# A change to a kernel

A Trainium2 kernel in Tile. Each change is traced through the code before it is run; then its result is given, and at the end why.

## The inputs

From the reference program:

~~~python
kernel_name = 'mk_perceiver_d2_seqx_r4_81c5ff'
~~~

The reference program's inputs, by name, type and shape:

~~~text
x: float32 [16, 64, 256]
ctx_1024: float32 [16, 1601, 256]
mask_BxS2_if0: int32 [16, 1601]
L0_xattn_Wk: float32 [256, 256]
L0_xattn_bk: float32 [256]
L0_xattn_Wv: float32 [256, 256]
L0_xattn_bv: float32 [256]
L0_xattn_Wq: float32 [256, 256]
L0_xattn_bq: float32 [256]
L0_xattn_Woff: float32 [80, 256]
L0_xattn_boff: float32 [80]
L0_xattn_Wo: float32 [256, 256]
L0_xattn_bo: float32 [256]
L0_attn_Wq: float32 [256, 256]
L0_attn_bq: float32 [256]
L0_attn_Wk: float32 [256, 256]
L0_attn_bk: float32 [256]
L0_attn_Wv: float32 [256, 256]
L0_attn_bv: float32 [256]
L0_attn_Wo: float32 [256, 256]
L0_attn_bo: float32 [256]
L0_attn_layerscale: float32 [256]
L0_ffn_router_scale: float32 [256]
L0_ffn_router_w: float32 [256, 8]
L0_ffn_gating_w: float32 [8, 2, 512, 256]
L0_ffn_linear_w: float32 [8, 512, 256]
L0_ffn_per_expert_scale: float32 [8]
L1_xattn_Wq: float32 [256, 1024]
L1_xattn_Wk: float32 [256, 1024]
L1_xattn_Wv: float32 [256, 1024]
L1_xattn_Wk_ip: float32 [256, 1024]
L1_xattn_Wv_ip: float32 [256, 1024]
L1_xattn_Wo: float32 [1024, 256]
L1_xattn_bo: float32 [256]
L1_attn_in_proj_w: float32 [512, 256]
L1_attn_conv_w: float32 [256, 4]
L1_attn_conv_b: float32 [256]
L1_attn_x_proj_w: float32 [33, 256]
L1_attn_A_log: float32 [256, 16]
L1_attn_D_param: float32 [256]
L1_attn_out_proj_w: float32 [256, 256]
L1_ffn_router_w: float32 [32, 256]
L1_ffn_router_bias: float32 [32]
L1_ffn_gate_w: float32 [32, 128, 256]
L1_ffn_up_w: float32 [32, 128, 256]
L1_ffn_down_w: float32 [32, 256, 128]
L1_ffn_sgate_w: float32 [512, 256]
L1_ffn_sup_w: float32 [512, 256]
L1_ffn_sdown_w: float32 [256, 512]
~~~

## The kernel

This version passes the check below. Parts that the changes do not touch are left out, as marked.

~~~python
import math
from contextlib import ExitStack
import concourse.bass as bass
import concourse.tile as tile
from concourse import mybir
from concourse._compat import with_exitstack
from concourse.masks import make_identity
F32 = mybir.dt.float32
I32 = mybir.dt.int32
AF = mybir.ActivationFunctionType
ALU = mybir.AluOpType
AX = mybir.AxisListType
PSUM = bass.MemoryType.PSUM
DRAM = bass.MemoryType.DRAM
P = 128
B, S, D = 16, 64, 256
M = 1601
KC = D // P
H0, NK, HD0 = 16, 5, 16
NS = H0 * NK
LEFT = -NK // 2
HU = 4
RP = 2
E0, HID0, TOP0 = 8, 512, 2
H1, HD1, INNER, TEXT = 16, 64, 1024, 77
IMG = M - TEXT
NHP = H1 // 2
CM = IMG // P
CR = IMG - CM * P
NCH = CM + 1
NB = NCH // 4
NST, NCONV = 16, 4
E1, HID1, TOP1, HS1 = 32, 128, 4, 512
NPAIR = B * S // P
NG = 4
TG = NPAIR // NG
TOK = TG * P
LN_EPS = 1e-5
BIAS_A = [("bkv", 512), ("bq", 256), ("boff", NS), ("bo", 256), ("abqkv", 768), ("abo", 256),
          ("als", 256), ("pes", E0), ("xbo", 256)]
@with_exitstack
def perceiver_kernel(ctx: ExitStack, tc: tile.TileContext, a: dict, out: bass.AP):
    nc = tc.nc
    def mk(pool, shape, tag, dtype=F32, bufs=None):
        return pool.tile(list(shape), dtype, tag=tag, name=tag, bufs=bufs)
    const = ctx.enter_context(tc.tile_pool(name="const", bufs=1))
    small = ctx.enter_context(tc.tile_pool(name="small", bufs=3))
    dram = ctx.enter_context(tc.tile_pool(name="dram", bufs=1, space=DRAM))
    ident = mk(const, [P, P], "ident")
    make_identity(nc, ident)
    x4 = mk(const, [P, NPAIR, D], "x4")
    def copy(i, o, x):
        if i % 2:
            nc.scalar.copy(o, x)
        else:
            nc.vector.tensor_copy(o, x)
    def mm(o, pairs):
        for i, (l, r) in enumerate(pairs):
            nc.tensor.matmul(o, lhsT=l, rhs=r, start=i == 0, stop=i == len(pairs) - 1)
    def layer_norm(pairs, tag):
        n = len(pairs)
        mv = mk(small, [P, n, 2], f"mv{n}")
        for i, (x, _) in enumerate(pairs):
            st = mk(small, [P, 6], "bst", bufs=4)
            nc.vector.bn_stats(st, x)
# ... lines 66 to 70 left out
        nc.vector.reciprocal(rs, sd)
        for i, (x, o) in enumerate(pairs):
            nc.vector.tensor_scalar(o, x, mv[:, i, 0:1], rs[:, i : i + 1], ALU.subtract, ALU.mult)
    def ranks(pool, l, n, tri, k, tag):
# ... lines 75 to 86 left out
    def softmax_rows(l, n, tag):
        mx = mk(small, [P, 1], f"smx{tag}")
        nc.vector.tensor_reduce(mx, l, AX.X, ALU.max, negate=True)
        p = mk(small, [P, n], f"smp{tag}")
        sm = mk(small, [P, 1], f"sms{tag}")
        nc.scalar.activation(p, l, AF.Exp, bias=mx, accum_out=sm)
        nc.vector.reciprocal(sm, sm)
        nc.vector.tensor_scalar(p, p, sm, None, ALU.mult)
        return p
    def lower(pool, n, tag):
        t = mk(pool, [P, n, n], tag)
        nc.gpsimd.memset(t, 1.0)
        nc.gpsimd.affine_select(out=t, in_=t, pattern=[[1, n], [-1, n]], compare_op=ALU.is_gt,
                                fill=0.0, base=0, channel_multiplier=0)
        return t
    kp = "(k p) n -> p k n"
    psc = ctx.enter_context(tc.tile_pool(name="psc", bufs=4, space=PSUM))
    pmm = ctx.enter_context(tc.tile_pool(name="pmm", bufs=4, space=PSUM))
    def bank():
        return mk(pmm, [P, 512], "mm")
    def big():
        return mk(psc, [P, 512], "st")
    def transposes(blocks, ncol=P):
        rows = blocks[0].shape[0]
        t = bank().rearrange("p (i n) -> p i n", n=P)
        for i, b in enumerate(blocks):
            nc.tensor.transpose(t[:ncol, i, :rows], b, ident[:rows, :rows])
        return t
    def load(pool, tag, src, shape, bufs=None):
        t = mk(pool, shape, tag, bufs=bufs)
        nc.sync.dma_start(out=t, in_=src)
        return t
    def normed(tiles, tag, pool):
        xn = mk(pool, [P, len(tiles), D], tag + "n", bufs=1)
        layer_norm([(x4[:, j, :], xn[:, i, :]) for i, j in enumerate(tiles)], tag)
        return xn
    def turned(xn, n, tag, pool):
        xt = mk(pool, [P, KC, n * P], tag + "t", bufs=1)
        for i in range(0, n, 2):
            m = min(2, n - i)
            tp = transposes([xn[:, i + t, k * P : (k + 1) * P] for k in range(KC) for t in range(m)])
            nc.scalar.copy(
                xt[:, :, i * P : (i + m) * P].rearrange("p k (t n) -> p k t n", n=P),
                tp[:, : KC * m, :].rearrange("p (k t) n -> p k t n", t=m),
            )
        return xt
    def biases(pool, tag, names, src):
        at, i0, o = 0, None, {}
        for name, n in BIAS_A:
            if name in names:
                i0 = at if i0 is None else i0
                o[name] = (at - i0, n)
                i1 = at + n
            at += n
        t = mk(pool, [P, i1 - i0], tag, bufs=1)
        nc.sync.dma_start(out=t, in_=src[i0:i1].unsqueeze(0).to_broadcast([P, i1 - i0]))
        return {k: t[:, a0 : a0 + n] for k, (a0, n) in o.items()}
    def run(z, n=1):
        for _ in range(n):
            next(z, None)
    def drain(z):
        for _ in z:
            pass
    def chain(gens):
        for z in gens:
            yield from z() if callable(z) else z
    att = []
    for t in range(TG):
        z = mk(const, [P, P], f"att{t}")
        nc.gpsimd.memset(z, 0.0)
        att.append(z)
    qbds = [mk(const, [P, NHP, 2, 2, S], f"qbd{i}") for i in range(2)]
    pts = [mk(const, [P, NCH, P], f"pt{i}") for i in range(2)]
    tri0 = lower(const, E0, "tri0")
    rws = mk(const, [P, KC, E0], "rws")
    rsc = mk(const, [P, KC], "rsc")
    sx = ctx.enter_context(ExitStack())
    xw = sx.enter_context(tc.tile_pool(name="xw", bufs=1))
    tables = [mk(dram, [H0 * M, 4 * HD0], f"tab{j}") for j in range(NPAIR)]
    ktd = mk(dram, [B, P, NHP, TEXT], "ktd")
    vtd = mk(dram, [B * TEXT, INNER], "vtd")
    cvs = {}
    sgp = ExitStack()
    tc.swap_default_side()
    gp = sgp.enter_context(tc.tile_pool(name="gp", bufs=2))
    tc.swap_default_side()
    skv = ExitStack()
    kvp = skv.enter_context(tc.tile_pool(name="kvp", bufs=2))
    wkv = load(kvp, "wkv", a["wkvT"].rearrange(kp, p=P), [P, KC, 512], 1)
    nc.scalar.dma_start(out=x4, in_=a["x"].rearrange("(t p) d -> p t d", p=P))
    mi = mk(gp, [B, M], "g", I32, bufs=4)
    nc.scalar.dma_start(out=mi, in_=a["mask"])
    bias = biases(gp, "brow", ("bkv", "bq", "boff"), a["bias_a"])
    wq = load(kvp, "wq", a["wqT"].rearrange(kp, p=P), [P, KC, D], 1)
    woff = load(kvp, "woff", a["woffT"].rearrange(kp, p=P), [P, KC, NS], 1)
    bqc = load(kvp, "bqc", a["bq"].rearrange("(k p) -> p k", p=P), [P, KC], 1)
    qp = mk(gp, [P, NPAIR, D], "qp", bufs=1)
    wt = mk(gp, [P, NPAIR, NS, 2], "wt", bufs=1)
    ix = mk(gp, [P, NPAIR, NS], "ix", I32, bufs=1)
    qb = mk(gp, [P, NPAIR, H0], "qb", bufs=1)
    mk1 = lambda n, tag, dt=F32: mk(kvp, [P, n], tag, dt, bufs=1)
    ones = mk(kvp, [B, S], "ones", bufs=1)
    nc.gpsimd.memset(ones, 1.0)
    qi, hi = mk1(NS, "qi", I32), mk1(NS, "hi", I32)
    for j in range(2):
        r = slice(j * S, (j + 1) * S)
        nc.gpsimd.iota(qi[r].rearrange("p (h k) -> p h k", h=H0), [[0, H0], [1, NK]], base=LEFT, channel_multiplier=1)
        nc.gpsimd.iota(hi[r].rearrange("p (h k) -> p h k", h=H0), [[M, H0], [0, NK]], base=j * M * H0, channel_multiplier=0)
    lt, sgn, la, nla, il, zl = (mk1(NPAIR, n) for n in ("lt", "sgn", "la", "nla", "il", "zl"))
    qref, hbase = mk1(NS, "qref"), mk1(NS, "hbase")
    def lengths():
        mf = mk(gp, [B, M], "g", bufs=4)
        nc.vector.tensor_copy(mf, mi)
        ln = mk(kvp, [B, 1], "ln", bufs=1)
        nc.vector.tensor_reduce(ln, mf, AX.X, ALU.add)
        nc.vector.tensor_scalar(ln, ln, -1.0, float(M - 1), ALU.mult, ALU.add)
        dg = mk(kvp, [B, B], "dg", bufs=1)
        nc.vector.tensor_scalar(dg, ident[:B, :B], ln, None, ALU.mult)
        nc.vector.tensor_copy(qref, qi)
        nc.vector.tensor_copy(hbase, hi)
        yield
        pl = bank()
        dge = dg.rearrange("p (j two) -> p two j", two=2)
        for j in range(2):
            nc.tensor.matmul(pl[j * S : (j + 1) * S, :NPAIR], lhsT=ones, rhs=dge[:, j, :], start=True, stop=True)
        nc.vector.tensor_copy(lt, pl[:, :NPAIR])
        nc.vector.tensor_scalar(sgn, lt, 0.0, -2.0, ALU.is_lt, ALU.mult)
        nc.vector.tensor_scalar(sgn, sgn, 1.0, None, ALU.add)
        nc.vector.tensor_tensor(la, lt, sgn, ALU.mult)
        nc.vector.tensor_scalar(nla, la, -1.0, None, ALU.mult)
        nc.vector.reciprocal(il, la)
        nc.vector.tensor_scalar(zl, il, 0.0, None, ALU.mult)
        yield
    def samples(g):
        t0 = g * TG
        xn = normed(range(t0, t0 + TG), "s", kvp)
        yield
        xt = turned(xn, TG, "s", kvp)
        yield
        for t in range(TG):
            pq = bank()
            mm(pq[:, :D], [(xt[:, k, t * P : (t + 1) * P], wq[:, k, :]) for k in range(KC)])
            nc.vector.tensor_tensor(qp[:, t0 + t, :], pq[:, :D], bias["bq"], ALU.add)
        qt = mk(kvp, [P, KC, TOK], "qt", bufs=1)
        for e in range(KC):
            pq = bank()
            mm(pq[:, :TOK], [(wq[:, k, e * P : (e + 1) * P], xt[:, k, :]) for k in range(KC)])
            nc.vector.tensor_scalar(qt[:, e, :], pq[:, :TOK], bqc[:, e : e + 1], None, ALU.add)
        yield
        x_ = mk(kvp, [P, TG, NS], "x_", bufs=1)
        u = mk(kvp, [P, TG, NS], "u_", bufs=1)
        ui = mk(kvp, [P, TG, NS], "ui", I32, bufs=1)
        for t in range(TG):
            j = t0 + t
            c = slice(j, j + 1)
            po = bank()
            mm(po[:, :NS], [(qt[:, e, t * P : (t + 1) * P], woff[:, e, :]) for e in range(KC)])
            xs, us = x_[:, t, :], u[:, t, :]
            nc.vector.tensor_tensor(xs, po[:, :NS], bias["boff"], ALU.add)
            nc.vector.tensor_tensor(xs, xs, qref, ALU.add)
            nc.vector.tensor_scalar(xs, xs, sgn[:, c], None, ALU.mult)
            nc.vector.tensor_scalar(ui[:, t, :], xs, il[:, c], None, ALU.mult)
            nc.vector.tensor_copy(us, ui[:, t, :])
            nc.vector.scalar_tensor_tensor(xs, us, nla[:, c], xs, ALU.mult, ALU.add)
            nc.vector.tensor_scalar(us, xs, 0.0, la[:, c], ALU.is_lt, ALU.mult)
            nc.vector.tensor_tensor(xs, xs, us, ALU.add)
            nc.vector.tensor_scalar(xs, xs, sgn[:, c], 1.0 / (M - 1), ALU.mult, ALU.mult)
        nc.vector.tensor_scalar(x_, x_, 2.0, -1.0, ALU.mult, ALU.add)
        nc.vector.tensor_scalar(x_, x_, 1.0, float(M), ALU.add, ALU.mult)
        nc.vector.tensor_scalar(x_, x_, -1.0, 0.5, ALU.add, ALU.mult)
        f0 = mk(kvp, [P, TG, NS], "f0", bufs=1)
        nc.vector.tensor_copy(ui, x_)
        nc.vector.tensor_copy(f0, ui)
        nc.vector.tensor_tensor(u, f0, x_, ALU.is_gt)
        nc.vector.tensor_tensor(f0, f0, u, ALU.subtract)
        nc.vector.tensor_scalar(f0, f0, 0.0, float(M - 2), ALU.max, ALU.min)
        nc.vector.tensor_tensor(x_, x_, f0, ALU.subtract)
        wg_ = wt[:, t0 : t0 + TG]
        for c in range(2):
            if c:
                nc.vector.tensor_scalar(x_, x_, -1.0, None, ALU.add)
            nc.vector.tensor_scalar(u, x_, -1.0, 1.0, ALU.mult, ALU.add)
            nc.vector.scalar_tensor_tensor(u, x_, 1.0, u, ALU.add, ALU.min)
            nc.vector.tensor_scalar(wg_[:, :, :, c], u, 0.0, None, ALU.max)
        for t in range(TG):
            j = t0 + t
            nc.vector.tensor_scalar(wt[:, j], wt[:, j], zl[:, j : j + 1], None, ALU.add)
            nc.vector.tensor_tensor(f0[:, t, :], f0[:, t, :], hbase, ALU.add)
        nc.vector.tensor_scalar(ix[:, t0 : t0 + TG, :], f0, float(2 * HD0), None, ALU.mult)
        for t in range(TG):
            y = mk(gp, [P, D], "pr", bufs=1)
            nc.vector.tensor_tensor(
                y.rearrange("p (h d) -> p h d", d=HD0), qp[:, t0 + t, :].rearrange("p (h d) -> p h d", d=HD0),
                bias["bkv"].rearrange("p (h e) -> p h e", h=H0)[:, :, :HD0], ALU.mult,
            )
            nc.vector.tensor_reduce(qb[:, t0 + t, :], y.rearrange("p (h d) -> p h d", d=HD0), AX.X, ALU.add)
        yield
    def keys_values():
        held = None
        def project(b, m0, w, r, cxt):
            tab = tables[b // 2].rearrange("n e -> (n e)").rearrange("(b h m e) -> b h m e", b=2, h=H0, e=2 * HD0)
            kv = mk(kvp, [P, H0, RP, 2 * HD0], "kv", bufs=2)
            for i in range(r):
                pk = big()
                mm(pk[:w], [(cxt[:, k * r + i, :w], wkv[:, k, :]) for k in range(KC)])
                nc.scalar.copy(kv[:w, :, i, :], pk[:w].rearrange("p (h e) -> p h e", h=H0))
            nc.scalar.dma_start(
                out=tab[b % 2, :, m0 : m0 + w * r, :].rearrange("h (p r) e -> p h (r e)", r=r),
                in_=kv[:w, :, :r, :].rearrange("p h r e -> p h (r e)"),
            )
        for b in range(B):
            for m0 in range(0, M, RP * P):
                w = min(P, M - m0)
                r = RP if w == P else 1
                cx = mk(kvp, [P, RP, D], "cx", bufs=3)
                nc.sync.dma_start(
                    out=cx[:w, :r, :], in_=a["ctx"][b, m0 : m0 + w * r, :].rearrange("(p r) d -> p r d", r=r)
                )
                tp = transposes([cx[:w, i, k * P : (k + 1) * P] for k in range(KC) for i in range(r)])
                cxt = mk(kvp, [P, KC * RP, P], "cxt")
                nc.scalar.copy(cxt[:, : KC * r, :w], tp[:, : KC * r, :w])
                if held:
                    project(*held)
                held = (b, m0, w, r, cxt)
                yield
        project(*held)
        yield
    units = [(j, h0) for j in range(NPAIR) for h0 in range(0, H0, HU)]
    gts = {}
    def gather(i):
        j, h0 = units[i]
        gt = gts[i] = mk(gp, [P, HU, NK * 2, 2 * HD0], "g", bufs=4)
        gf = gt.rearrange("p h j e -> p (h j e)")
        for s in range(HU * NK):
            nc.gpsimd.indirect_dma_start(
                out=gf[:, s * 4 * HD0 : (s + 1) * 4 * HD0],
                out_offset=None,
                in_=tables[j],
                in_offset=bass.IndirectOffsetOnAxis(ap=ix[:, j, h0 * NK + s : h0 * NK + s + 1], axis=1),
            )
    def attend(i):
        j, h0 = units[i]
        if j not in cvs:
            cvs[j] = mk(const, [P, D], "cv", bufs=4)
        cv = cvs[j]
        n = HU * NK
        hs = slice(h0, h0 + HU)
        gt = gts.pop(i)
        w = wt[:, j, h0 * NK : h0 * NK + n, :].rearrange("p (h k) c -> p h (k c)", k=NK)
        q = qp[:, j, h0 * HD0 : (h0 + HU) * HD0].rearrange("p (h d) -> p h d", d=HD0)
        sh = [P, HU, 2 * NK, HD0]
        pr = mk(gp, sh, "pr", bufs=1)
        nc.vector.tensor_tensor(pr, gt[:, :, :, :HD0], q.unsqueeze(2).to_broadcast(sh), ALU.mult)
        s2 = mk(gp, [P, HU, 2 * NK], "s2")
        nc.vector.tensor_reduce(s2, pr, AX.X, ALU.add)
# ... lines 342 to 347 left out
        nc.vector.tensor_tensor(sc, sc, mx.unsqueeze(2).to_broadcast([P, HU, NK]), ALU.subtract)
        nc.scalar.activation(sc, sc, AF.Exp, scale=0.5 / math.sqrt(HD0))
        yield
        nc.vector.tensor_reduce(mx, sc, AX.X, ALU.add)
# ... lines 352 to 355 left out
            s2.rearrange("p h (k c) -> p h k c", c=2),
            w.rearrange("p h (k c) -> p h k c", c=2),
            sc.unsqueeze(3).to_broadcast([P, HU, NK, 2]),
            ALU.mult,
        )
        nc.vector.tensor_tensor(pr, gt[:, :, :, HD0:], s2.unsqueeze(3).to_broadcast(sh), ALU.mult)
        c4 = cv[:, h0 * HD0 : (h0 + HU) * HD0].rearrange("p (h d) -> p h d", d=HD0)
        nc.vector.tensor_reduce(c4, pr.rearrange("p h j d -> p h d j"), AX.X, ALU.add)
        nc.vector.tensor_reduce(mx, s2, AX.X, ALU.add)
        vb = mk(gp, [P, HU, HD0], "vb")
        nc.vector.tensor_tensor(
            vb, bias["bkv"].rearrange("p (h e) -> p h e", h=H0)[:, h0 : h0 + HU, HD0:],
            mx.unsqueeze(2).to_broadcast([P, HU, HD0]), ALU.mult,
        )
        nc.vector.tensor_tensor(c4, c4, vb, ALU.add)
        if i + 4 < len(units):
            gather(i + 4)
        yield
    def texts(tp_):
        rows = B * TEXT
        nt = (rows + P - 1) // P
        tx = mk(tp_, [P, nt, D], "tx")
        for b in range(B):
            r = b * TEXT
            while r < (b + 1) * TEXT:
                e = min((b + 1) * TEXT, (r // P + 1) * P)
                nc.gpsimd.dma_start(
                    out=tx[r % P : r % P + e - r, r // P, :], in_=a["ctx"][b, r - b * TEXT : e - b * TEXT, :]
                )
                r = e
        wvt = load(tp_, "wvt", a["xwv"].rearrange(kp, p=P), [P, KC, INNER])
        wks = [load(tp_, "kts", a["xwkT"][h * 512 : (h + 1) * 512, :].rearrange("(c p) d -> p c d", p=P), [P, 4, D], 2)
               for h in range(2)]
        wkt = mk(tp_, [P, KC, INNER], "wkt")
        tt = mk(tp_, [P, KC, rows], "tt")
        yield
        for h in range(2):
            for k in range(KC):
                tp = transposes([wks[h][:, c, k * P : (k + 1) * P] for c in range(4)])
                nc.scalar.copy(wkt[:, k, h * 512 : (h + 1) * 512], tp.rearrange("p i n -> p (i n)"))
            yield
        for c in range(nt):
            w = min(P, rows - c * P)
            tp = transposes([tx[:w, c, k * P : (k + 1) * P] for k in range(KC)])
            nc.scalar.copy(tt[:, :, c * P : c * P + w], tp[:, :KC, :w])
            if c % 2:
                yield
        n4 = 4 * TEXT
        for q in range(B // 4):
            for hp in range(NHP):
                if hp % 4 == 0:
                    kt = mk(tp_, [P, 4, n4], "kts", bufs=2)
                pk = bank()
                mm(pk[:, :n4], [(wkt[:, k, hp * P : (hp + 1) * P], tt[:, k, q * n4 : (q + 1) * n4]) for k in range(KC)])
                nc.scalar.copy(kt[:, hp % 4, :], pk[:, :n4])
                if hp % 4 == 3:
                    for i in range(4):
                        nc.sync.dma_start(out=ktd[q * 4 + i, :, hp - 3 : hp + 1, :], in_=kt[:, :, i * TEXT : (i + 1) * TEXT])
                if hp % 2:
                    yield
        for c in range(nt):
            w = min(P, rows - c * P)
            v = mk(tp_, [P, INNER], "vtw", bufs=2)
            for h in range(2):
                pv = bank()
                mm(pv[:w], [(tt[:, k, c * P : c * P + w], wvt[:, k, h * 512 : (h + 1) * 512]) for k in range(KC)])
                nc.scalar.copy(v[:w, h * 512 : (h + 1) * 512], pv[:w])
            nc.sync.dma_start(out=vtd[c * P : c * P + w, :], in_=v[:w])
            yield
    def middle(g, lp):
        tiles = range(g * TG, (g + 1) * TG)
        xg = x4[:, g * TG : (g + 1) * TG, :]
        def wload(src, shape):
            return load(lp, "w", src, shape, 4)
        bs = biases(lp, "lbias", ("bo", "abqkv", "abo", "als", "pes"), a["bias_a"])
        wo = wload(a["woT"].rearrange(kp, p=P), [P, KC, D])
        aw2 = [wload(a["awqkvT"].rearrange(kp, p=P)[:, :, c0 : c0 + n], [P, KC, n]) for c0, n in ((0, 2 * D), (2 * D, D))]
        awo = wload(a["awoT"].rearrange(kp, p=P), [P, KC, D])
        cts = []
        for t in range(TG):
            cv = cvs.pop(g * TG + t)
            tp = transposes([cv[:, k * P : (k + 1) * P] for k in range(KC)])
            ct = mk(lp, [P, KC, P], "ct")
            nc.scalar.copy(ct, tp[:, :KC, :])
            cts.append(ct)
        yield
        for t in range(TG):
            po = bank()
            mm(po[:, :D], [(cts[t][:, k, :], wo[:, k, :]) for k in range(KC)])
            xs = xg[:, t, :]
            nc.vector.tensor_tensor(xs, xs, bs["bo"], ALU.add)
            nc.vector.tensor_tensor(xs, po[:, :D], xs, ALU.add)
        xn = normed(tiles, "x", lp)
        yield
        xt = turned(xn, TG, "x", lp)
        yield
        qkv = mk(lp, [P, TG, 3 * D], "qkv", bufs=1)
        for t in range(TG):
            cols = slice(t * P, (t + 1) * P)
            for i, (c0, n) in enumerate(((0, 2 * D), (2 * D, D))):
                pq = bank()
                mm(pq[:, :n], [(xt[:, k, cols], aw2[i][:, k, :]) for k in range(KC)])
                nc.vector.tensor_tensor(qkv[:, t, c0 : c0 + n], pq[:, :n], bs["abqkv"][:, c0 : c0 + n], ALU.add)
            yield
# ... lines 460 to 463 left out
        for t in range(TG):
            tp = transposes([qk[2 * t + i][:, k * P : (k + 1) * P] for i in range(2) for k in range(KC)])
            qkt = mk(lp, [P, 4, P], "qkt")
            nc.scalar.copy(qkt, tp)
            qkts.append(qkt)
        yield
        for t in range(TG):
            ps = bank()
            mm(ps[:, :P], [(qkts[t][:, 2 + k, :], qkts[t][:, k, :]) for k in range(KC)])
            for j in range(2):
                r = slice(j * S, (j + 1) * S)
# ... lines 475 to 479 left out
        for t in range(TG):
# ... lines 481 to 487 left out
            ot = mk(lp, [P, KC, P], "ct")
            nc.scalar.copy(ot.rearrange("p k n -> p (k n)"), pv[:, : KC * P])
            ots.append(ot)
        yield
        for t in range(TG):
            pp = bank()
            mm(pp[:, :D], [(ots[t][:, e, :], awo[:, e, :]) for e in range(KC)])
            y = mk(lp, [P, D], "y")
            nc.vector.tensor_tensor(y, pp[:, :D], bs["abo"], ALU.add)
            nc.vector.tensor_tensor(y, y, bs["als"], ALU.mult)
            nc.vector.tensor_tensor(xg[:, t, :], xg[:, t, :], y, ALU.add)
        xn = normed(tiles, "x", lp)
        yield
        xt = turned(xn, TG, "x", lp)
        ss = mk(lp, [P, TG], "ss")
        for t in range(TG):
            y = mk(lp, [P, D], "y")
            nc.scalar.activation(y, xn[:, t, :], AF.Square, accum_out=ss[:, t : t + 1])
        nc.vector.tensor_scalar(ss, ss, 1.0 / D, 1e-6, ALU.mult, ALU.add)
        nc.scalar.activation(ss, ss, AF.Sqrt)
# ... lines 508 to 510 left out
        for t in range(TG):
            pr = bank()
            mm(pr[:, :E0], [(xt[:, k, t * P : (t + 1) * P], rws[:, k, :]) for k in range(KC)])
            l = mk(lp, [P, E0], "lg")
            nc.vector.tensor_scalar(l, pr[:, :E0], ss[:, t : t + 1], 1.0 / math.sqrt(D), ALU.mult, ALU.mult)
# ... lines 516 to 527 left out
        nh = HID0 // 2
        held = None
        def second(e, act, lin):
            po = bank().rearrange("p (t d) -> p t d", t=TG)
            for t in range(TG):
                mm(po[:, t, :], [(act[:, c, t * P : (t + 1) * P], lin[:, c, :]) for c in range(HID0 // P)])
                nc.vector.scalar_tensor_tensor(
                    xg[:, t, :], po[:, t, :], cw[:, t, e : e + 1], xg[:, t, :], ALU.mult, ALU.add
                )
# ... lines 537 to 558 left out
    class Cross:
        def __init__(self, xc):
            self.xc = xc
            self.n = 0
            self.cn, self.ctx, self.kt, self.vt, self.ptt = {}, {}, {}, {}, {}
            self.qf, self.yt, self.w, self.ot, self.os = {}, {}, {}, {}, {}
            self.xn, self.pe = {}, {}
        def loads(self, b):
            if b >= B:
                return
            cn = self.cn[b] = mk(self.xc, [P, NCH, D + 1], "cn", bufs=2)
            nc.gpsimd.memset(cn[:, :, D:], 1.0)
            nc.sync.dma_start(
                out=cn[:, :CM, :D], in_=a["ctx"][b, TEXT : TEXT + CM * P, :].rearrange("(p c) d -> p c d", c=CM)
            )
            nc.sync.dma_start(out=cn[:CR, CM, :D], in_=a["ctx"][b, TEXT + CM * P :, :])
        def text_loads(self, b):
            if b >= B:
                return
            self.kt[b] = load(self.xp, "kt", ktd[b], [P, NHP, TEXT], 1)
            vt = self.vt[b] = mk(self.xp, [P, INNER], "vt", bufs=2)
            nc.sync.dma_start(out=vt[:TEXT], in_=vtd[b * TEXT : (b + 1) * TEXT, :])
        def weights(self, b, h):
            if b < B:
                self.w[b, h] = load(xw, "wk", a["xwkiT"][h * 512 : (h + 1) * 512, :].rearrange("(c p) d -> p c d", p=P), [P, 4, D], 2)
        def turn(self, b):
# ... lines 585 to 589 left out
            for k in range(KC):
# ... lines 591 to 599 left out
                nc.scalar.copy(ct[:, k, IMG:], ct[:, k, : NCH * P - IMG])
        def queries(self, t, part):
            if t >= NPAIR:
                return
# ... lines 604 to 635 left out
        def text_turn(self, b, h):
            if b >= B:
                return
            if h == 0:
                self.ptt[b] = mk(self.xp, [P, NHP, P], "ptt", bufs=2)
            pe = self.pe.pop((b, h))
            tp = transposes([pe[:, i, :] for i in range(4)], TEXT)
            nc.scalar.copy(self.ptt[b][:TEXT, h * 4 : h * 4 + 4, :], tp[:TEXT])
        def fold(self, n):
            if n >= B * NHP:
                return
            b, hp = divmod(n, NHP)
            w = self.w[b, hp // 4]
            rhs = qbds[b // 2 % 2][:, hp, b % 2].rearrange("p h q -> p (h q)")
            pf = bank()
            for k in range(KC):
                nc.tensor.matmul(pf[:, k * P : (k + 1) * P], lhsT=w[:, hp % 4, k * P : (k + 1) * P], rhs=rhs,
                                 start=True, stop=True)
            qf = self.qf[n] = mk(self.xp, [P, KC, P], "qf", bufs=2)
            nc.scalar.copy(qf.rearrange("p c n -> p (c n)"), pf[:, : KC * P])
        def out(self, n):
# ... lines 657 to 669 left out
            nc.scalar.copy(self.yt[t][:, hp, bb, :], py[:, :S])
        def project(self, t):
            if t < 0:
                return
            yt = self.yt.pop(t)
            po = bank()
            for q4 in range(2):
                w = load(xw, "wq", a["xwo"][q4 * 512 : (q4 + 1) * 512, :].rearrange("(c p) d -> p c d", p=P), [P, 4, D], 2)
                for c in range(4):
                    nc.tensor.matmul(
                        po[:, :D], lhsT=yt[:, q4 * 4 + c].rearrange("p b q -> p (b q)"), rhs=w[:, c, :],
                        start=q4 + c == 0, stop=q4 * 4 + c == NHP - 1,
                    )
            xs = x4[:, t, :]
            nc.vector.tensor_tensor(xs, xs, xbo, ALU.add)
            nc.vector.tensor_tensor(xs, po[:, :D], xs, ALU.add)
        def product(self, n, part, po):
            b = n // NHP
            pt, cn = pts[n % 2], self.cn[b]
            for c in range(part * 4, part * 4 + 4):
                w = P if c < CM else CR
                nc.tensor.matmul(po, lhsT=pt[:w, c, :], rhs=cn[:w, c, :], start=c == 0, stop=c == NCH - 1)
        def turn_out(self, n):
            if n < 0:
                return
            os_ = self.os.pop(n)
            tp = transposes([os_[:, k * P : (k + 1) * P] for k in range(KC)])
            ot = self.ot[n] = mk(self.xp, [P, KC, P], "ot", bufs=2)
            nc.scalar.copy(ot, tp[:, :KC, :])
# ... lines 699 to 802 left out
    NR = 2 * NST + 1
    NS2 = TOK // S
    rows_d = [mk(dram, [NR, TOK], f"rows{g}") for g in range(NG)]
    class Ssm:
        def __init__(self, mp):
            self.mp = mp
            self.w_in = load(mp, "w_in", a["minT"].rearrange(kp, p=P), [P, KC, 2 * D])
            self.w_xp = load(mp, "w_xp", a["mxpT"].rearrange(kp, p=P), [P, KC, NR])
            self.w_out = load(mp, "w_out", a["moutT"].rearrange(kp, p=P), [P, KC, D])
            self.cw = load(mp, "cw", a["mconv"].rearrange(kp, p=P), [P, KC, NCONV])
            self.cb = load(mp, "cb", a["mconvb"].rearrange("(k p) -> p k", p=P), [P, KC])
            self.dp = load(mp, "dp", a["mD"].rearrange("(k p) -> p k", p=P), [P, KC])
            self.al = load(mp, "al", a["mA"].rearrange(kp, p=P), [P, KC, NST])
        def begin(self):
            nc.scalar.activation(self.al, self.al, AF.Exp)
            nc.vector.tensor_scalar(self.al, self.al, -1.0, None, ALU.mult)
            yield
        def group(self, g):
# ... lines 821 to 852 left out
            def spread(r0, n, tag, bufs):
                t = mk(mp, [P, n, TOK], tag, bufs=bufs)
                nc.sync.dma_start(out=t, in_=rows_d[g][r0 : r0 + n, :].unsqueeze(0).to_broadcast([P, n, TOK]))
                return t
# ... lines 857 to 872 left out
            nc.vector.scalar_tensor_tensor(q_, q_, 1.0, e_, ALU.add, ALU.mult)
            nc.vector.tensor_scalar(dt, dt, 0.0, None, ALU.max)
            nc.vector.scalar_tensor_tensor(dt, q_, 2.0, dt, ALU.mult, ALU.add)
            yield
            dx = mk(mp, sh, "dx")
            y = mk(mp, sh, "ys")
            nc.vector.tensor_tensor(dx, xc, dt.unsqueeze(1).to_broadcast(sh), ALU.mult)
            for c in range(KC):
                nc.vector.tensor_scalar(y[:, c, :], xc[:, c, :], dp[:, c : c + 1], None, ALU.mult)
            def decay(n):
                da = mk(mp, sh, "da", bufs=2)
                for c in range(KC):
                    nc.scalar.activation(da[:, c, :], dt, AF.Exp, scale=al[:, c, n : n + 1])
                nc.gpsimd.memset(da.rearrange("p c (b s) -> p (c b) s", s=S)[:, :, 0:1], 0.0)
                return da
            da = decay(0)
            yield
            for n in range(NST):
                i = n - n % 2
                pb, pc = bc[i]
                nxt = decay(n + 1) if n + 1 < NST else None
                db = mk(mp, sh, "db", bufs=2)
                nc.vector.tensor_tensor(db, dx, pb[:, n % 2, :].unsqueeze(1).to_broadcast(sh), ALU.mult)
# ... lines 896 to 902 left out
                nc.gpsimd.tensor_tensor(y, y, hc, ALU.add)
                if n % 2 and i + 4 < NST:
                    bc[i + 4] = (spread(i + 4, 2, "pb", 2), spread(NST + i + 4, 2, "pc", 2))
                da = nxt
# ... lines 907 to 909 left out
            for t in range(TG):
                po = bank()
                mm(po[:, :D], [(y[:, c, t * P : (t + 1) * P], w_out[:, c, :]) for c in range(KC)])
                nc.vector.tensor_tensor(x4[:, g * TG + t, :], po[:, :D], x4[:, g * TG + t, :], ALU.add)
            yield
    def mixture(tiles, ep, side):
        nt, t0 = len(tiles), tiles[0]
        nn = nt * P
        xn = normed(tiles, "f", ep)
        xt = turned(xn, nt, "f", ep)
        gw = mk(ep, [P, nt, E1], "gw", bufs=2)
        def router(t):
            pr = bank()
            mm(pr[:, :E1], [(xt[:, k, t * P : (t + 1) * P], rw[:, k, :]) for k in range(KC)])
            l = mk(ep, [P, E1], "lg1", bufs=2)
            nc.vector.tensor_tensor(l, pr[:, :E1], rb, ALU.add)
# ... lines 926 to 934 left out
        def second(e, act, wd):
            for i in range(0, nt, 2):
                po = bank().rearrange("p (t d) -> p t d", t=2)
                for t in range(2):
                    mm(po[:, t, :], [(act[:, (i + t) * P : (i + t + 1) * P], wd)])
                if e < 0:
                    xs = x4[:, t0 + i : t0 + i + 2, :]
                    nc.vector.tensor_tensor(xs, po, xs, ALU.add)
                else:
                    for t in range(2):
                        xs = x4[:, t0 + i + t, :]
                        nc.vector.scalar_tensor_tensor(xs, po[:, t, :], gw[:, i + t, e : e + 1], xs, ALU.mult, ALU.add)
        held = None
        for e in range(-(HS1 // P), E1):
            wg = mk(ep, [P, KC, 2, HID1], "wg", bufs=4)
            wd = mk(ep, [P, D], "wd", bufs=5)
            if e < 0:
                c = e + HS1 // P
                for k in range(KC):
                    nc.sync.dma_start(out=wg[:, k], in_=a["sguT"][k * P : (k + 1) * P, :, c * P : (c + 1) * P])
                nc.sync.dma_start(out=wd, in_=a["sdownT"][c * P : (c + 1) * P, :])
            else:
                nc.sync.dma_start(out=wg, in_=a["guT"][e].rearrange("(k p) i h -> p k i h", p=P))
                nc.sync.dma_start(out=wd, in_=a["down1T"][e])
            pg, pu = big()[:, :nn], big()[:, :nn]
            mm(pg, [(wg[:, k, 0, :], xt[:, k, :]) for k in range(KC)])
            mm(pu, [(wg[:, k, 1, :], xt[:, k, :]) for k in range(KC)])
            if held:
                second(*held)
            act = mk(ep, [P, nn], "act", bufs=3)
            sl = mk(ep, [P, nn], "sl", bufs=2)
            nc.scalar.activation(sl, pg, AF.Silu)
            nc.vector.tensor_tensor(act, sl, pu, ALU.mult)
            if e < 0:
                router(e + HS1 // P)
            held = (e, act, wd)
            if side is not None:
                next(side, None)
        second(*held)
        nc.sync.dma_start(
            out=out[t0 * P : (t0 + nt) * P, :].rearrange("(t p) d -> p t d", p=P), in_=x4[:, t0 : t0 + nt, :]
        )
    ET = mybir.EngineType
    with tc.manual_schedule(engines={ET.PE, ET.DVE, ET.Activation}):
        for z in qbds:
            nc.gpsimd.memset(z, 0.0)
        for z in pts:
            nc.gpsimd.memset(z[:, CM, :], 0.0)
        nc.sync.dma_start(out=rsc, in_=a["rscale"].rearrange("(k p) -> p k", p=P))
        nc.sync.dma_start(out=rws, in_=a["router0"].rearrange(kp, p=P))
        xbo = biases(const, "xbo", ("xbo",), a["bias_a"])["xbo"]
        kv = keys_values()
        stx = ExitStack()
        tpp = stx.enter_context(tc.tile_pool(name="tpp", bufs=1))
        early = chain([lengths()] + [samples(g) for g in range(NG)])
        text = texts(tpp)
        s = 0
        attends = chain([(lambda i=i: attend(i)) for i in range(len(units))])
        done = 0
        def attend_to(n):
            nonlocal done
            while done < 2 * n:
                next(attends, None)
                done += 1
        mids = None
        for s in range(B * 7 + 1):
            run(kv)
            if s >= 1:
                run(early)
            if s == 14:
                for i in range(4):
                    gather(i)
            if s >= 18:
                run(text)
            if s == 78:
                drain(text)
                stx.close()
                tc.swap_default_side()
                slp = ExitStack()
                lp = slp.enter_context(tc.tile_pool(name="lp", bufs=2))
                tc.swap_default_side()
                for k in range(KC):
                    nc.vector.tensor_scalar(rws[:, k, :], rws[:, k, :], rsc[:, k : k + 1], None, ALU.mult)
            if s >= 26:
                n2 = (s - 26) * 2 // 5
                while done < min(n2, 2 * 16):
                    next(attends, None)
                    done += 1
            if done >= 2 * 8 and s > 78:
                if mids is None:
                    mids = middle(0, lp)
                run(mids)
        drain(kv)
        skv.close()
        if mids is None:
            attend_to(8)
            mids = middle(0, lp)
        wvi = load(xw, "wvi", a["xwvi"].rearrange(kp, p=P), [P, KC, INNER])
        xc = sx.enter_context(tc.tile_pool(name="xc", bufs=1))
        cr = Cross(xc)
        cr.loads(0)
        k = 0
        for _ in mids:
            k += 1
            if k % 4 == 0 and done < 2 * 16:
                next(attends, None)
                done += 1
        attend_to(16)
        k = 0
        for _ in middle(1, lp):
            k += 1
            if k % 4 == 0 and done < 2 * 20:
                next(attends, None)
                done += 1
        slp.close()
        xp = sx.enter_context(tc.tile_pool(name="xp", bufs=1))
        drain(cr.begin(xp))
        while done < 2 * len(units):
            cr.step(attends)
            done += 1
        sgp.close()
        tc.swap_default_side()
        slp = ExitStack()
        lp = slp.enter_context(tc.tile_pool(name="lp2", bufs=2))
        tc.swap_default_side()
# ... lines 1060 to 1064 left out
        tc.swap_default_side()
        sm_ = ExitStack()
        mp = sm_.enter_context(tc.tile_pool(name="mp", bufs=1))
        tc.swap_default_side()
# ... lines 1069 to 1078 left out
        ep = ctx.enter_context(tc.tile_pool(name="ep", bufs=1))
        tri1 = lower(ep, E1, "tri1")
        rw = load(ep, "rw", a["router1T"].rearrange(kp, p=P), [P, KC, E1])
        rb = load(ep, "rb", a["router1b"].unsqueeze(0).to_broadcast([P, E1]), [P, E1])
        side = ssm.group(3)
        mixture(range(0, 4), ep, side)
# ... lines 1085 to 1087 left out
def _arrays(i):
    import numpy as np
    n = {k: np.asarray(v) for k, v in i.items()}
    c = np.ascontiguousarray
    x0, a0, f0, x1, m1, f1 = "L0_xattn_", "L0_attn_", "L0_ffn_", "L1_xattn_", "L1_attn_", "L1_ffn_"
    def heads(w):
        return w.reshape(H0, 1, HD0, -1)
    wkv = np.concatenate([heads(n[x0 + "Wk"]), heads(n[x0 + "Wv"])], 1).reshape(2 * D, D)
    bkv = np.concatenate([heads(n[x0 + "bk"]), heads(n[x0 + "bv"])], 1).reshape(2 * D)
    rows = {
        "bkv": bkv, "bq": n[x0 + "bq"], "boff": n[x0 + "boff"], "bo": n[x0 + "bo"],
        "abqkv": np.concatenate([n[a0 + "bq"], n[a0 + "bk"], n[a0 + "bv"]]), "abo": n[a0 + "bo"],
        "als": n[a0 + "layerscale"], "pes": n[f0 + "per_expert_scale"], "xbo": n[x1 + "bo"],
    }
    gate = n[f0 + "gating_w"].reshape(E0, 2, 2, HID0 // 2, D).transpose(0, 2, 4, 1, 3)
    gu = np.stack([n[f1 + "gate_w"], n[f1 + "up_w"]], 1).transpose(0, 3, 1, 2)
    sgu = np.stack([n[f1 + "sgate_w"], n[f1 + "sup_w"]], 0).transpose(2, 0, 1)
# ... lines 1105 to 1141 left out
def kernel(**inputs):
# ... lines 1143 to 1149 left out
    aps = {
        k: nc.dram_tensor(f"in_{k}", v.shape, _mybir.dt.from_np(v.dtype), kind="ExternalInput").ap()
        for k, v in arrays.items()
    }
    o = nc.dram_tensor("out_0", (B * S, D), F32, kind="ExternalOutput").ap()
# ... lines 1155 to 1159 left out
~~~

## The check

Each version is built for the chip and then run in the instruction-level simulator with its race detector on. The run must end, and the outputs must be finite and agree with the reference within bounds. A version can fail by a data race, a semaphore race, a deadlock, NaN or inf, wrong values, a read of memory that it has not written, or a refusal by the build. The simulator fills memory that was never written with NaN and refuses most reads of bytes that still belong to an earlier tile. Tile gives a tile its slot at its first write; tiles of one tag take their slots in the order in which the code first writes them, while other ready work may be reordered; a deadlock over slots is found when the kernel is built. The race detector takes semaphore waits and drains, with what follows from them, as order. Queue order serves between TensorE's matmuls and transposes, except in the row-tile case below; on another engine it does not order a compute instruction's write after an earlier compute instruction's read, whatever the distance. It also counts as data races, when nothing orders them, two engines on one PSUM bank and 32-partition quadrant, reads included; two matmuls from different row tiles of one tiling mode into one bank and quadrant; and two Pool instructions in which different Q7 cores both read or both write the same 16 partitions, the cores being counted from each operand's start partition. A wait on an engine's compute instruction covers its earlier compute instructions. Most reads of SBUF or PSUM bytes last written under another tensor's name are refused, padding included.

## Change 1, to the kernel above

~~~diff
--- before.py
+++ after.py
@@ -20,7 +20,7 @@
 NS = H0 * NK
 LEFT = -NK // 2
 HU = 4
-RP = 2
+RP = 4
 E0, HID0, TOP0 = 8, 512, 2
 H1, HD1, INNER, TEXT = 16, 64, 1024, 77
 IMG = M - TEXT
@@ -172,20 +172,34 @@
     tc.swap_default_side()
     skv = ExitStack()
     kvp = skv.enter_context(tc.tile_pool(name="kvp", bufs=2))
+    stx = ExitStack()
+    tpp = stx.enter_context(tc.tile_pool(name="tpp", bufs=1))
+    spans = [(b, m0, RP if M - m0 >= RP * P else 1) for b in range(B) for m0 in range(0, M, RP * P)]
+    cxs = {}
+    def cx_load(i):
+        if i < len(spans):
+            b, m0, r = spans[i]
+            w = min(P, M - m0)
+            cx = cxs[i] = mk(kvp, [P, RP, D], "cx", bufs=2)
+            nc.sync.dma_start(
+                out=cx[:w, :r, :], in_=a["ctx"][b, m0 : m0 + w * r, :].rearrange("(p r) d -> p r d", r=r)
+            )
+    cx_load(0)
     wkv = load(kvp, "wkv", a["wkvT"].rearrange(kp, p=P), [P, KC, 512], 1)
+    cx_load(1)
     nc.scalar.dma_start(out=x4, in_=a["x"].rearrange("(t p) d -> p t d", p=P))
     mi = mk(gp, [B, M], "g", I32, bufs=4)
     nc.scalar.dma_start(out=mi, in_=a["mask"])
     bias = biases(gp, "brow", ("bkv", "bq", "boff"), a["bias_a"])
-    wq = load(kvp, "wq", a["wqT"].rearrange(kp, p=P), [P, KC, D], 1)
-    woff = load(kvp, "woff", a["woffT"].rearrange(kp, p=P), [P, KC, NS], 1)
-    bqc = load(kvp, "bqc", a["bq"].rearrange("(k p) -> p k", p=P), [P, KC], 1)
+    wq = load(tpp, "wq", a["wqT"].rearrange(kp, p=P), [P, KC, D], 1)
+    woff = load(tpp, "woff", a["woffT"].rearrange(kp, p=P), [P, KC, NS], 1)
+    bqc = load(tpp, "bqc", a["bq"].rearrange("(k p) -> p k", p=P), [P, KC], 1)
     qp = mk(gp, [P, NPAIR, D], "qp", bufs=1)
     wt = mk(gp, [P, NPAIR, NS, 2], "wt", bufs=1)
     ix = mk(gp, [P, NPAIR, NS], "ix", I32, bufs=1)
     qb = mk(gp, [P, NPAIR, H0], "qb", bufs=1)
-    mk1 = lambda n, tag, dt=F32: mk(kvp, [P, n], tag, dt, bufs=1)
-    ones = mk(kvp, [B, S], "ones", bufs=1)
+    mk1 = lambda n, tag, dt=F32: mk(tpp, [P, n], tag, dt, bufs=1)
+    ones = mk(tpp, [B, S], "ones", bufs=1)
     nc.gpsimd.memset(ones, 1.0)
     qi, hi = mk1(NS, "qi", I32), mk1(NS, "hi", I32)
     for j in range(2):
@@ -197,10 +211,10 @@
     def lengths():
         mf = mk(gp, [B, M], "g", bufs=4)
         nc.vector.tensor_copy(mf, mi)
-        ln = mk(kvp, [B, 1], "ln", bufs=1)
+        ln = mk(tpp, [B, 1], "ln", bufs=1)
         nc.vector.tensor_reduce(ln, mf, AX.X, ALU.add)
         nc.vector.tensor_scalar(ln, ln, -1.0, float(M - 1), ALU.mult, ALU.add)
-        dg = mk(kvp, [B, B], "dg", bufs=1)
+        dg = mk(tpp, [B, B], "dg", bufs=1)
         nc.vector.tensor_scalar(dg, ident[:B, :B], ln, None, ALU.mult)
         nc.vector.tensor_copy(qref, qi)
         nc.vector.tensor_copy(hbase, hi)
@@ -219,23 +233,23 @@
         yield
     def samples(g):
         t0 = g * TG
-        xn = normed(range(t0, t0 + TG), "s", kvp)
-        yield
-        xt = turned(xn, TG, "s", kvp)
+        xn = normed(range(t0, t0 + TG), "s", tpp)
+        yield
+        xt = turned(xn, TG, "s", tpp)
         yield
         for t in range(TG):
             pq = bank()
             mm(pq[:, :D], [(xt[:, k, t * P : (t + 1) * P], wq[:, k, :]) for k in range(KC)])
             nc.vector.tensor_tensor(qp[:, t0 + t, :], pq[:, :D], bias["bq"], ALU.add)
-        qt = mk(kvp, [P, KC, TOK], "qt", bufs=1)
+        qt = mk(tpp, [P, KC, TOK], "qt", bufs=1)
         for e in range(KC):
             pq = bank()
             mm(pq[:, :TOK], [(wq[:, k, e * P : (e + 1) * P], xt[:, k, :]) for k in range(KC)])
             nc.vector.tensor_scalar(qt[:, e, :], pq[:, :TOK], bqc[:, e : e + 1], None, ALU.add)
         yield
-        x_ = mk(kvp, [P, TG, NS], "x_", bufs=1)
-        u = mk(kvp, [P, TG, NS], "u_", bufs=1)
-        ui = mk(kvp, [P, TG, NS], "ui", I32, bufs=1)
+        x_ = mk(tpp, [P, TG, NS], "x_", bufs=1)
+        u = mk(tpp, [P, TG, NS], "u_", bufs=1)
+        ui = mk(tpp, [P, TG, NS], "ui", I32, bufs=1)
         for t in range(TG):
             j = t0 + t
             c = slice(j, j + 1)
@@ -254,7 +268,7 @@
         nc.vector.tensor_scalar(x_, x_, 2.0, -1.0, ALU.mult, ALU.add)
         nc.vector.tensor_scalar(x_, x_, 1.0, float(M), ALU.add, ALU.mult)
         nc.vector.tensor_scalar(x_, x_, -1.0, 0.5, ALU.add, ALU.mult)
-        f0 = mk(kvp, [P, TG, NS], "f0", bufs=1)
+        f0 = mk(tpp, [P, TG, NS], "f0", bufs=1)
         nc.vector.tensor_copy(ui, x_)
         nc.vector.tensor_copy(f0, ui)
         nc.vector.tensor_tensor(u, f0, x_, ALU.is_gt)
@@ -282,34 +296,42 @@
             nc.vector.tensor_reduce(qb[:, t0 + t, :], y.rearrange("p (h d) -> p h d", d=HD0), AX.X, ALU.add)
         yield
     def keys_values():
-        held = None
-        def project(b, m0, w, r, cxt):
-            tab = tables[b // 2].rearrange("n e -> (n e)").rearrange("(b h m e) -> b h m e", b=2, h=H0, e=2 * HD0)
-            kv = mk(kvp, [P, H0, RP, 2 * HD0], "kv", bufs=2)
-            for i in range(r):
+        held = kv = None
+        def project(i, cxt, q):
+            nonlocal kv
+            b, m0, r = spans[i]
+            w = min(P, M - m0)
+            if q == 0:
+                kv = mk(kvp, [P, H0, RP, 2 * HD0], "kv", bufs=2)
+            for c in range(2 * q, min(2 * q + 2, r)):
                 pk = big()
-                mm(pk[:w], [(cxt[:, k * r + i, :w], wkv[:, k, :]) for k in range(KC)])
-                nc.scalar.copy(kv[:w, :, i, :], pk[:w].rearrange("p (h e) -> p h e", h=H0))
-            nc.scalar.dma_start(
-                out=tab[b % 2, :, m0 : m0 + w * r, :].rearrange("h (p r) e -> p h (r e)", r=r),
-                in_=kv[:w, :, :r, :].rearrange("p h r e -> p h (r e)"),
-            )
-        for b in range(B):
-            for m0 in range(0, M, RP * P):
-                w = min(P, M - m0)
-                r = RP if w == P else 1
-                cx = mk(kvp, [P, RP, D], "cx", bufs=3)
-                nc.sync.dma_start(
-                    out=cx[:w, :r, :], in_=a["ctx"][b, m0 : m0 + w * r, :].rearrange("(p r) d -> p r d", r=r)
+                mm(pk[:w], [(cxt[:, c, k, :w], wkv[:, k, :]) for k in range(KC)])
+                nc.scalar.copy(kv[:w, :, c, :], pk[:w].rearrange("p (h e) -> p h e", h=H0))
+            if 2 * q + 2 >= r:
+                tab = tables[b // 2].rearrange("n e -> (n e)").rearrange("(b h m e) -> b h m e", b=2, h=H0, e=2 * HD0)
+                nc.scalar.dma_start(
+                    out=tab[b % 2, :, m0 : m0 + w * r, :].rearrange("h (p r) e -> p h (r e)", r=r),
+                    in_=kv[:w, :, :r, :].rearrange("p h r e -> p h (r e)"),
                 )
-                tp = transposes([cx[:w, i, k * P : (k + 1) * P] for k in range(KC) for i in range(r)])
-                cxt = mk(kvp, [P, KC * RP, P], "cxt")
-                nc.scalar.copy(cxt[:, : KC * r, :w], tp[:, : KC * r, :w])
-                if held:
-                    project(*held)
-                held = (b, m0, w, r, cxt)
+        for i, (b, m0, r) in enumerate(spans):
+            w = min(P, M - m0)
+            cx = cxs.pop(i)
+            cxt = mk(kvp, [P, RP, KC, P], "cxt")
+            for q in range(RP // 2):
+                if 2 * q < r:
+                    m = min(2, r - 2 * q)
+                    tp = transposes([cx[:w, 2 * q + t, k * P : (k + 1) * P] for t in range(m) for k in range(KC)])
+                    nc.scalar.copy(
+                        cxt[:, 2 * q : 2 * q + m, :, :w].rearrange("p r k n -> p (r k) n"), tp[:, : KC * m, :w]
+                    )
+                if q + 1 == RP // 2:
+                    cx_load(i + 2)
+                if held and 2 * q < held[2]:
+                    project(held[0], held[1], q)
                 yield
-        project(*held)
+            held = (i, cxt, r)
+        for q in range((held[2] + 1) // 2):
+            project(held[0], held[1], q)
         yield
     units = [(j, h0) for j in range(NPAIR) for h0 in range(0, H0, HU)]
     gts = {}
@@ -374,16 +396,16 @@
     def texts(tp_):
         rows = B * TEXT
         nt = (rows + P - 1) // P
-        tx = mk(tp_, [P, nt, D], "tx")
+        txs = [mk(tp_, [P, 4, D], "vtw", bufs=3) for _ in range(0, nt, 4)]
         for b in range(B):
             r = b * TEXT
             while r < (b + 1) * TEXT:
                 e = min((b + 1) * TEXT, (r // P + 1) * P)
                 nc.gpsimd.dma_start(
-                    out=tx[r % P : r % P + e - r, r // P, :], in_=a["ctx"][b, r - b * TEXT : e - b * TEXT, :]
+                    out=txs[r // P // 4][r % P : r % P + e - r, r // P % 4, :], in_=a["ctx"][b, r - b * TEXT : e - b * TEXT, :]
                 )
                 r = e
-        wvt = load(tp_, "wvt", a["xwv"].rearrange(kp, p=P), [P, KC, INNER])
+        wvt = load(xw, "wvi", a["xwv"].rearrange(kp, p=P), [P, KC, INNER])
         wks = [load(tp_, "kts", a["xwkT"][h * 512 : (h + 1) * 512, :].rearrange("(c p) d -> p c d", p=P), [P, 4, D], 2)
                for h in range(2)]
         wkt = mk(tp_, [P, KC, INNER], "wkt")
@@ -396,7 +418,7 @@
             yield
         for c in range(nt):
             w = min(P, rows - c * P)
-            tp = transposes([tx[:w, c, k * P : (k + 1) * P] for k in range(KC)])
+            tp = transposes([txs[c // 4][:w, c % 4, k * P : (k + 1) * P] for k in range(KC)])
             nc.scalar.copy(tt[:, :, c * P : c * P + w], tp[:, :KC, :w])
             if c % 2:
                 yield
@@ -415,7 +437,7 @@
                     yield
         for c in range(nt):
             w = min(P, rows - c * P)
-            v = mk(tp_, [P, INNER], "vtw", bufs=2)
+            v = mk(tp_, [P, INNER], "vtw", bufs=3)
             for h in range(2):
                 pv = bank()
                 mm(pv[:w], [(tt[:, k, c * P : c * P + w], wvt[:, k, h * 512 : (h + 1) * 512]) for k in range(KC)])
@@ -984,8 +1006,6 @@
         nc.sync.dma_start(out=rws, in_=a["router0"].rearrange(kp, p=P))
         xbo = biases(const, "xbo", ("xbo",), a["bias_a"])["xbo"]
         kv = keys_values()
-        stx = ExitStack()
-        tpp = stx.enter_context(tc.tile_pool(name="tpp", bufs=1))
         early = chain([lengths()] + [samples(g) for g in range(NG)])
         text = texts(tpp)
         s = 0
~~~

### Trace

1. The hunks in order, without judgement.
 - `RP = 4`: shapes of `cx`, `cxt`, `kv`.
 - `stx`/`tpp` opened right after `kvp`. New `spans`, `cxs`, `cx_load`, with `cx` at bufs 2. `cx_load(0)` and `cx_load(1)` sit around the `wkv` load.
 - `wq`, `woff`, `bqc`, `ones`, the `mk1` tiles, `ln`, `dg`, and the tiles of `samples` move from `kvp` to `tpp`.
 - `keys_values` is rewritten: two yields per span, `project(i, cxt, q)`, and `cxt` as `[P, RP, KC, P]`.
 - `texts`: `tx` becomes three tiles of tag "vtw" (bufs 3), and `wvt` becomes tag "wvi" in `xw`.
 - The later opening of `stx`/`tpp` is removed. The driver loop over `s` is unchanged.

2. Spans. `range(0, 1601, 512)` gives m0 = 0, 512, 1024, 1536. The remainders are 1601, 1089, 577 and 65, so r = 4, 4, 4, 1 and the last w is 65. Coverage is 3*512 + 65 = 1601 rows. There are 64 spans, and batch b owns spans 4b to 4b+3. No row is missed or out of bounds.

3. Does the `cx` rotation hold? Loads 0 and 1 fill both slots. In trip i, `cx_load(i + 2)` is traced after both transposes of `cx` i, so its wait is on instructions already traced. Trip 3 (r = 1) skips the q = 1 transpose but still loads span 5. At i = 62 and 63 the guard `i < len(spans)` stops the loads, and every popped key was stored two trips earlier. No slot cycle arises.

4. Layout of `cxt`. The blocks run `for t in range(m) for k in range(KC)`, so block t*2+k. The destination `"p r k n -> p (r k) n"` has the same order, and its strides merge (256 = 2*128). The read is `cxt[:, c, k, :w]`. For w = 65 only columns 0..64 are written and read. One bank holds four blocks of 128 fp32, exactly 2 KiB.

5. `kv`. With r = 4, q = 0 copies c = 0, 1 and q = 1 copies c = 2, 3, then stores since 4 >= 4. With r = 1, q = 0 copies c = 0 and stores since 2 >= 1. The guard `2 * q < held[2]` skips q = 1 there. After the loop, `(1 + 1) // 2` = 1 projects span 63. `nonlocal kv` binds the outer name. `cxt` has two slots: trip i+1 needs that of i-1, whose last matmul was traced in trip i.

6. Space. In `kvp`, `cx` goes 6144 to 8192, `cxt` 4096 to 8192 and `kv` 8192 to 16384 bytes: +14336. In `tpp`, `tx` (10240) leaves and "vtw" goes 8192 to 12288, while `wvt` (8192) moves to the "wvi" tag that `xw` already has: -14336. The moved small tiles cancel while both pools live. After `stx.close()` at s = 78, `kvp` is larger by 14336 less about 13 KiB of moved tiles, roughly 1 KiB. That lies beside `lp`, whose full size is partly in omitted lines of `middle`, so its total cannot be formed. The earlier peak is unchanged.

7. Lifetimes of moved tiles. `early` takes 2 + 4*4 = 18 yields from s = 1, so it ends at s = 18, before the close at 78. The later `wvi` load reuses the slot after `drain(text)`, so Tile makes it wait on the text matmuls already traced.

8. "vtw". `range(0, 10, 4)` gives three tiles and three slots. Rows 0..1231 map to `txs[r // P // 4]`, and the last block (c = 9, w = 80) is index 1 of the third tile. All `tx` transposes are traced before the first `v`. Size is 4096 bytes both ways.

9. Pace against the driver loop. The old generator yielded 7 times per batch, so `if s == 14: gather(i)` followed run 15, which projected the last span of batch 1. Does that still hold? Trip i now has yields 2i and 2i+1. At s = 14, run 15 is trip 7, q = 0, with held = span 6. `project(6, cxt, 0)` copies c = 0, 1, and `2 * q + 2 >= r` is 2 >= 4, false, so no store. Span 6 (b = 1, rows 1024..1535) is stored at s = 15 and span 7 (rows 1536..1600) at s = 16. The four gathers of `tables[0]` are therefore traced before those stores.

10. Does Tile repair it? Tile follows traced order, so the late stores become writes after a read and wait for the gathers. This is ordered, hence no race, but the gathers see never-written DRAM in rows 1024..1600 of batch 1, for all 16 heads. The stores on the scalar queue wait only for Pool gathers whose `ix` (group 0 done at s = 6) and "g" slots are available: no deadlock.

11. Other gathers. `gather(4)` follows done = 2, where (s-26)*2//5 >= 2, at s = 31. `tables[1]` is complete at s = 32, since span 15 goes out in trip 16, q = 0; rows 1536..1600 of batch 3 are missing for unit 4. `gather(8)` is at s = 51 against completion at 48, `gather(12)` at 71 against 64, `gather(16)` at 91 against 80. `gather(20)` comes after `drain(kv)`. The rest are complete.

12. Are missing rows actually addressed? Positions are `qref` + offset, reduced modulo `la` = |1600 - sum(mask)|. `qref` starts at -5//2 = -3, so queries 0..2 have negative positions that wrap to about la - 3, unless the learned offset lifts them. Others stay near 0..64, unless a negative learned offset takes them below 0 as well. With an empty mask, la = 1600 and the index is about 1597, inside the missing rows for batches 1 and 3. With a half-filled random mask, la is about 800 and nothing missing is touched; a full mask gives la = 1. The body of `setup_inputs` is not shown, so this is the open quantity.

13. What a hit would produce. The gather copies NaN into `gt`, `attend` multiplies it by `q` and reduces, and softmax over the head spreads it into `cv` and x. Even a zero bilinear weight does not remove a NaN.

14. Weighing. Layout, slots, lifetimes and the early space balance close. The one fault is the unchanged `if s == 14` (and the pace giving s = 31) against a generator that now needs 16 yields per table plus one. Its effect depends on wrapped indices reaching rows from 1024 of batch 1. The forecast is NaN from unwritten table rows, with a substantial chance that the drawn mask keeps every index below them and the version passes.

Verdict before the run: it produces NaN or inf (chance of passing: 42 in 100).

### Result

The version produced NaN or inf.

~~~text
NonfiniteError: tab0_91 has 384 nan elements, 4.6875% of the runs that the gather moves
~~~

## Trying a fix

Step 9 found this. `tab0` is `tables[0]`, gathered at s = 14 before spans 6 and 7 are stored. One gather moves 128*64 = 8192 elements, so 384 are 4.6875%, or six partitions' runs. Step 11 names the same slip for `gather(4)`.

~~~diff
--- before.py
+++ after.py
@@ -1022,5 +1022,5 @@
             if s >= 1:
                 run(early)
-            if s == 14:
+            if s == 16:
                 for i in range(4):
                     gather(i)
@@ -1036,6 +1036,6 @@
                 for k in range(KC):
                     nc.vector.tensor_scalar(rws[:, k, :], rws[:, k, :], rsc[:, k : k + 1], None, ALU.mult)
-            if s >= 26:
-                n2 = (s - 26) * 2 // 5
+            if s >= 27:
+                n2 = (s - 27) * 2 // 5
                 while done < min(n2, 2 * 16):
                     next(attends, None)
~~~

`run(kv)` at s = 16 stores span 7 before the four gathers, and `gather(4)` moves to s = 32, just after span 15 is stored. Later gathers come at 52, 72 and 92 against 48, 64 and 80. No tile grows. The attends still reach 16 before s = 79. What remains is a shifted slot order or a later fault that the NaN stopped short of. Chance of passing: 88 in 100.

The patched version passed the check.

The run confirms that both moves together let the version pass; the second hunk was not tested alone, and the patched version was not run on a chip. The patch cures the fault: the stores now precede the reads. The first gathers are now traced two steps later and the first attend one step later. The margin stays thin: in step s = 16, and again in s = 32, the last store is traced just before its gather. Six whole partition runs fit the 384 elements, but the message does not say so.

## Why change 1 failed

Tile orders accesses as the code traces them, so a table store traced after a gather waits for it and cannot supply its rows. By the check's rule, unwritten memory holds NaN. Before the change, seven yields per batch protected `if s == 14:`: the fifteenth run projected the last span of batch 1. On a chip the same program would gather whatever DRAM held, so the run would be harmed (not run). The deciding rule comes from the code's trace order and the check's text.

The trace in hindsight. The forecast was right, by the right cause. Step 9 decided it and recounts correctly. Step 12 rested on the unprinted `setup_inputs`. The result settles its doubt, since at least one gather does address missing rows of `tables[0]`, though not what the mask is. Step 13 leaned on left-out lines of `attend`; the check stopped at the gather already. Step 11's second fault, `gather(4)` one step too early, also recounts, but no run showed it by itself; the patched version lacks it. Step 6 could not form the `lp` total, but the build reached the simulator, so space sufficed.

To carry over. When a change alters how often a generator yields, recount its yields against each fixed step number in the driver, and check that every table store is traced before the gather that reads it.
